# A change to a kernel

A Trainium2 kernel in raw Bass. Each change is traced through the code before it is run; then its result is given, and at the end why.

## The inputs

From the reference program:

~~~python
kernel_name = 'mk_gnn_preln_d4_gnn_r8_5c6352'
~~~

The reference program's inputs, by name, type and shape:

~~~text
x: float32 [3750, 256]
src: int32 [63750]
dst: int32 [63750]
edge_attr_64: float32 [63750, 64]
edge_type_8: int32 [63750]
L0_gnn_conv_weights: float32 [8, 4, 256, 64]
L0_gnn_attn_l: float32 [8, 4, 64]
L0_gnn_attn_r: float32 [8, 4, 64]
L0_gnn_h_bias: float32 [256]
L1_gnn_W: float32 [256, 10]
L1_gnn_bias: float32 [10]
L1_gnn_cluster_emb: float32 [10, 256]
L2_gnn_eps: float32 []
L2_gnn_ee_w1: float32 [64, 256]
L2_gnn_ee_b1: float32 [256]
L2_gnn_ee_w2: float32 [256, 256]
L2_gnn_ee_b2: float32 [256]
L2_gnn_w1: float32 [256, 1024]
L2_gnn_b1: float32 [1024]
L2_gnn_g1: float32 [1024]
L2_gnn_be1: float32 [1024]
L2_gnn_w2: float32 [1024, 1024]
L2_gnn_b2: float32 [1024]
L2_gnn_g2: float32 [1024]
L2_gnn_be2: float32 [1024]
L2_gnn_w3: float32 [1024, 256]
L2_gnn_b3: float32 [256]
L2_gnn_bn_g: float32 [256]
L2_gnn_bn_b: float32 [256]
L3_gnn_gamma: float32 [256]
L3_gnn_beta: float32 [256]
L3_gnn_W_l: float32 [256, 256]
L3_gnn_b_l: float32 [256]
L3_gnn_W_r: float32 [256, 256]
~~~

## The kernel

This version passes the check below. Parts that the changes do not touch are left out, as marked.

~~~python
from contextlib import ExitStack
import concourse.bass as bass
from concourse import mybir
P = 128
F32 = mybir.dt.float32
BF16 = mybir.dt.bfloat16
I32 = mybir.dt.int32
ALU = mybir.AluOpType
ACT = mybir.ActivationFunctionType
AX = mybir.AxisListType.X
DVE = mybir.EngineType.DVE
PE = mybir.EngineType.PE
BIG = 1e30
LN_EPS = 1e-5
class Steps:
    def __init__(self, eng, sem):
        self.eng, self.sem, self.n, self.u, self.per = eng, sem, 0, None, 0
    def __call__(self, ins):
        self.n += 1
        ins.then_inc(self.sem, 1)
        self.eng.wait_ge(self.sem, self.n if self.u is None else self.u * self.per + self.n)
    def enter(self, u, per):
        self.u, self.per, self.first = u, per, self.n
    def leave(self, trips):
        assert self.n - self.first == self.per, (self.n - self.first, self.per)
        self.n, self.u = self.first + trips * self.per, None
def gnn(nc, x, src, dst, edge_attr, edge_type, conv_w, attn_l, attn_r, h_bias, gcn_w, gcn_b, cluster,
        eps, ee_w1, ee_b1, ee_w2, ee_b2, w1, b1, g1, be1, w2, b2, g2, be2, w3, b3, bn_g, bn_b,
        gamma, beta, w_l, b_l, w_r, out):
    N, D = x.shape
    E = src.shape[0]
    R, H, _, DH = conv_w.shape
    RH = R * H
    K = gcn_w.shape[1]
    HID = w1.shape[1]
    ED = edge_attr.shape[1]
# ... lines 37 to 40 left out
    NPAD = NT * P
    LB, LT = 4, 125
    T = LB * LT
    IT = T // 10
    IL = IT // 2
    EFULL = E // P
    ETAIL = E - EFULL * P
    AW = NPAD + 40
    assert D == 2 * P and R * D == 2048 and NT % 2 == 0 and AW >= N + P and T * P >= E and EFULL == T - 2
    PAD_DST = 8000.0
    feat_d = nc.dram_tensor("feat_d", (NPAD, R * D), F32).ap()
    el_d = nc.dram_tensor("el_d", (NPAD, RH), F32).ap()
    y_d = nc.dram_tensor("y_d", (NPAD, K), F32).ap()
    h2_d = nc.dram_tensor("h2_d", (NPAD, D), F32).ap()
    h3_d = nc.dram_tensor("h3_d", (NPAD, D), F32).ap()
    rel_d = nc.dram_tensor("rel_d", (T * P,), BF16).ap()
    with ExitStack() as ctx:
        def sb(name, shape, dt=F32):
            return ctx.enter_context(nc.sbuf_tensor(name, shape, dt))
        def sem(name):
# ... lines 61 to 68 stand in the diff
        BG = sb("BG", [P, 15872])
        DREL = sb("DREL", [P, T + 5])
# ... lines 71 to 77 stand in the diff
        EPSC = sb("EPSC", [P, 1])
        W1A = sb("W1A", [ED + 1, D])
        EW2 = sb("EW2", [P, 2, D])
        GW = sb("GW", [P, 2, K])
        CE = sb("CE", [K, D])
        CW = sb("CW", [P, K])
        GB = sb("GB", [P, K])
        STAT = sb("STAT", [P, 2, 12])
        XST = sb("XST", [P, NT, 6])
        MV = sb("MV", [P, NT, 2])
        RS = sb("RS", [P, NT])
        NB = sb("NB", [P, NT])
        DG = sb("DG", [P, NT])
        COL = sb("COL", [P, 16])
        COL8 = sb("COL8", [P, 4, KH])
        SM = sb("SM", [P, 2, 8])
        YM = sb("YM", [P, 2, 8])
        REP = sb("REP", [LT, 2, LB, H])
        QEC = sb("QEC", [LT, 2, LB, H])
        QC = sb("QC", [LT, 4, LB])
# ... lines 98 to 106 stand in the diff
        ATT = STAGE
        MF, MB, MFN, MBN = (ACF[0:LT, 8192 + 512 * i:8704 + 512 * i] for i in range(4))
        TF, STF = (ACF[0:LT, 10240 + 512 * i:10752 + 512 * i] for i in range(2))
        RELQ = ACF[0:LT, 11264:11520].bitcast(BF16)
        DI, SI, TI = (SLF[0:LT, 512 * i:512 * i + 512].bitcast(I32) for i in range(3))
        DF, SF = (SLF[0:LT, 1536 + 512 * i:2048 + 512 * i] for i in range(2))
        RELF = SLF[0:LT, 0:512]
        TM = HSF[:, 0:T * R].rearrange("p (t r) -> p t r", r=R)
        OHT = HSF[:, 4000:5280].bitcast(BF16).rearrange("p (h q e) -> p h q e", h=2, q=2)
        ELS = HSF[:, 6560:6560 + NT * RH].rearrange("p (t r) -> p t r", r=RH)
        EF, EB, EX = (HSF[0:LT, 2048 * i:2048 * i + 2048].rearrange("p (h n) -> p h n", h=H) for i in range(3))
        HT = BG[:, 0:2 * NPAD].rearrange("p (c n) -> p c n", c=2)
        SA = BG[:, 2 * NPAD:15872]
        ELA = SA[:, 0:T * H]
# ... lines 121 to 134 left out
        OH = OHB[:, :].rearrange("p (k n) -> p k n", k=10)
        EA = AL[:, 0:320].rearrange("p (k n) -> p k n", k=5)
        EAT = AL[0:ED + 1, 320:960].rearrange("p (k n) -> p k n", k=5)
        Y = AL[:, 960:960 + NT * K].rearrange("p (t k) -> p t k", k=K)
        HM = [BG[:, 15104:15616], AL[:, 1260:1772], BG[:, 15616:15872]]
        Z = AL[:, 1260:1260 + NT * K].rearrange("p (t k) -> p t k", k=K)
        ZM = AL[:, 1560:1560 + NT]
        W1S = BG[:, 0:2048].rearrange("p (c n) -> p c n", c=2)
        W2S = BG[:, 2048:10240].rearrange("p (c n) -> p c n", c=KH)
        W3S = BG[:, 10240:12288].rearrange("p (c n) -> p c n", c=KH)
# ... lines 145 to 151 stand in the diff
        HIN = OHB[:, 0:512].rearrange("p (i c n) -> p i c n", i=2, c=2)
        H2R = OHB[:, 512:1024].rearrange("p (i n) -> p i n", i=2)
        WRAW = HSF[:, 0:1024].rearrange("p (w o n) -> p w o n", w=2, o=2)
        WLR = HSF[:, 1024:2048].rearrange("p (w c n) -> p w c n", w=2, c=2)
        HALL = BG[:, 0:NT * D].rearrange("p (t n) -> p t n", n=D)
        HR3 = AL[:, 0:2 * D].rearrange("p (i n) -> p i n", i=2)
        GMR, BTR, BLR = (HSF[:, 2048 + D * i:2048 + D * (i + 1)] for i in range(3))
        S = {}
        def s(name):
# ... lines 161 to 171 stand in the diff
            ins.then_inc(s(name), 1)
            eng.wait_ge(s(name), value)
        def pairs(eng, step=None, per=0):
            assert NJ % 3 == 0
            first = step.n if step else 0
            with eng.Fori(0, NJ // 3) as w:
                for b in range(3):
                    if step:
                        step.enter(3 * w + b, per)
                    yield 3 * w + b
                    if step:
                        assert step.n - first == per
                        step.n = first
            if step:
                step.n, step.u = first + NJ * per, None
# ... lines 187 to 191 left out
        def bc(ap, shape):
            return ap.broadcast_to(shape)
# ... lines 194 to 197 left out
        def _(sp):
# ... lines 199 to 235 left out
            for i in range(2):
                sp.sem_inc(s(f"stage_out{i}"), 16)
# ... lines 238 to 255 left out
            def edge_rows(par, u, last):
                sp.wait_ge(s("ea_used"), IT * par + u + 1)
# ... lines 258 to 276 left out
            sp.wait_ge(s("agg_ps"), 3 * T + 20)
# ... lines 278 to 304 left out
        def _(pool):
            step = Steps(pool, s("pool_steps"))
            step(pool.memset(IDENT[:, :], 0.0))
            pool.affine_select(out=IDENT[:, :], in_=IDENT[:, :], compare_op=ALU.not_equal, fill=1.0, base=0,
                               pattern=[[-1, P]], channel_multiplier=1).then_inc(s("const_ready"), 1)
            pool.iota(IOTA[:, :], pattern=[[1, P]], base=0, channel_multiplier=0,
# ... lines 311 to 355 stand in the diff
            def rstd(l):
                act.wait_ge(s("norm_stats"), l + 1)
# ... lines 358 to 367 left out
                    act.activation(ring(l, t), X[:, t, :], ACT.Relu, scale=RS[:, t:t + 1],
                                   bias=NB[:, t:t + 1]).then_inc(s(f"n{l}_hr"), 1)
# ... lines 370 to 382 stand in the diff
            act.wait_ge(s("e_shift"), 1)
            act.activation(EX, EX, ACT.Exp).then_inc(s("e_exp"), 1)
            act.wait_ge(s("e_exp"), 1)
            act.activation(EF, EX, ACT.Copy).then_inc(s("x_sb"), 1)
            act.activation(EB, EX, ACT.Copy).then_inc(s("x_sb"), 1)
            act.wait_ge(s("alpha_ps"), 1)
            step(act.activation(AL[:, 0:T * H].rearrange("p (b t h) -> p b h t", b=LB, h=H),
                                PS[:, 0:LB, 0:LT * H].rearrange("p b (h t) -> p b h t", h=H), ACT.Copy))
            with act.Fori(0, IL) as w:
                step.enter(w, 4)
                for b in range(2):
                    for h in range(2):
                        t = 10 * (2 * w + b) + 5 * h
                        step(act.activation(ALS[:, h, :], AL[:, bass.ds(t * H, 5 * H)], ACT.Copy))
                        gathered(act, 1, w, b, h)
                        for k in range(5):
                            for q in range(H):
                                v = SLOTS[b][:, 5 * h + k, q * DH:(q + 1) * DH]
                                a = k * H + q
                                last = act.activation(v, v, ACT.Copy, scale=ALS[:, h, a:a + 1])
                            last.then_inc(s("msg_ready"), 1)
                step.leave(IL)
# ... lines 405 to 407 left out
            def edge_hidden(par):
                with act.Fori(0, IT) as u:
# ... lines 410 to 416 stand in the diff
            edge_hidden(0)
            act.wait_ge(s("z_shift"), 1)
            act.activation(Z, Z, ACT.Exp).then_inc(s("z_exp"), 1)
            act.wait_ge(s("z_soft"), 1)
            for q in range(-(-NT // 4)):
                n = min(4, NT - 4 * q)
                act.wait_ge(s("g1_tp"), q + 1)
                act.activation(STRS[q // 5][:, (q % 5) * 4 * P:((q % 5) * 4 + n) * P], PS[0:K, q % 4, 0:n * P],
                               ACT.Copy).then_inc(s("g1_st"), 1)
# ... lines 426 to 468 left out
            with act.Fori(0, NJ) as j:
                for i in range(2):
                    t = 2 * j + i
                    act.wait_ge(s("n3_tp"), t + 1)
                    act.activation(HR3[:, i, :], HALL[:, bass.ds(t, 1), :], ACT.Copy).then_inc(s("n3_hr"), 1)
        @block.tensor
        def _(pe):
            def turn(out_ap, in_ap, k):
                return pe.transpose(out_ap, in_ap, IDENT[0:k, 0:k])
            pe.sem_inc(s("agg_ps"), 20)
# ... lines 479 to 488 left out
            def turn_ring(l, t):
# ... lines 490 to 493 left out
                turn(PS[:, t % 4, P:D], ring(l, t)[:, P:D], P).then_inc(s(f"n{l}_tp"), 1)
# ... lines 495 to 510 left out
            pe.sem_inc(s("tab_ps"), 8)
# ... lines 512 to 542 left out
            for b in range(LB):
                turn(PS[0:H, 4, b * LT:(b + 1) * LT], REP[:, 0, b, :], LT)
                last = turn(PS[0:H, 5, b * LT:(b + 1) * LT], REP[:, 1, b, :], LT)
            last.then_inc(s("rep_ps"), 1)
            for r in range(2):
                pe.wait_ge(s("ends"), r + 1)
                for b in range(LB):
                    turn(PS[0:H, 6, b * LT:(b + 1) * LT], QE[:, 0, b, :], LT)
                    last = turn(PS[0:H, 7, b * LT:(b + 1) * LT], QE[:, 1, b, :], LT)
                last.then_inc(s("ends_ps"), 1)
                pe.wait_ge(s("carry"), r + 1)
                for b in range(LB):
                    turn(PS[0:LT, 4, b * H:(b + 1) * H], CF[:, b * LT:(b + 1) * LT], H)
                    last = turn(PS[0:LT, 5, b * H:(b + 1) * H], CBK[:, b * LT:(b + 1) * LT], H)
                last.then_inc(s("carry_ps"), 1)
            pe.wait_ge(s("alpha_t"), 1)
            for b in range(LB):
# ... lines 560 to 569 stand in the diff
                    elif k % 5 == 0:
# ... lines 571 to 591 stand in the diff
                    for kk in range(2 * q, min(2 * q + 2, 5)):
# ... lines 593 to 630 stand in the diff
                        step_pair(w, False, beside)
# ... lines 632 to 644 stand in the diff
                    turn_ring(1, t)
                if t >= 2:
                    v = t - 2
                    pe.wait_ge(s("n1_ht"), v + 1)
                    for c in range(2):
                        last = pe.matmul(PS[:, 4, v * K:(v + 1) * K], HT[:, c, v * P:(v + 1) * P], GW[:, c, :],
                                         start=(c == 0), stop=(c == 1))
            last.then_inc(s("n1_ps"), 1)
            pe.sem_inc(s("ea_used"), 1)
            pe.wait_ge(s("b1_relu"), 1)
            for f in range(2):
                for c in range(2):
# ... lines 657 to 666 stand in the diff
            for q in range(NQ + 1):
                if q < NQ:
                    if q >= 4:
                        pe.wait_ge(s("g1_st"), q - 3)
                    for t in range(4 * q, min(4 * q + 4, NT)):
                        last = turn(PS[0:K, q % 4, (t % 4) * P:(t % 4 + 1) * P], Z[:, t, :], P)
# ... lines 673 to 678 left out
                        pe.matmul(PS[:, 4 + t % 4, 0:D], STRS[t // 20][:, (t % 20) * P:(t % 20 + 1) * P], CE[:, :],
                                  start=True, stop=True).then_inc(s("g1_mm"), 1)
# ... lines 681 to 690 stand in the diff
                        last = pe.matmul(PS[:, 2 * i, f * P:(f + 1) * P], EW2[:, c, f * P:(f + 1) * P],
                                         HS[:, c, bass.ds((2 * j + i) * P, P)], start=(c == 0), stop=(c == 1))
                last.then_inc(s(f"m_ee{i}"), 1)
            def dense(i, lhs, w, banks, width, to):
                kc = w.shape[1]
                for q in banks:
                    for c in range(kc):
                        last = pe.matmul(PS[:, to + q, 0:width], lhs[:, i, c, :], w[:, c, q * width:(q + 1) * width],
                                         start=(c == 0), stop=(c == kc - 1))
                return last
            def dense1(i, j):
                pe.wait_ge(s(f"m_hin{i}"), j + 1)
                dense(i, HIN, W1S, range(2), 512, 2 * i).then_inc(s(f"m_ps{i}"), 1)
# ... lines 704 to 750 left out
            pe.sem_inc(s("n3_tp"), 2)
            pe.wait_ge(s("w3_sb"), 2)
            def self_turn(j):
                for i in range(2):
                    pe.wait_ge(s("n3_hr"), 2 * j + i + 1)
                    pe.nop(nofuse=True)
                    turn(PS[:, 2 + i, 0:P], HR3[:, i, 0:P], P)
                    turn(PS[:, 2 + i, P:D], HR3[:, i, P:D], P).then_inc(s("n3_tp"), 1)
            def self_product(j):
                for i in range(2):
                    pe.wait_ge(s("n3_ht"), 2 * j + i + 1)
                    pe.wait_ge(s("n3_done"), 2 * j + i + 1)
                    for c in range(2):
# ... lines 764 to 776 stand in the diff
        def _(dve):
            step = Steps(dve, s("dve_steps"))
            tt, ts, stt, cp = dve.tensor_tensor, dve.tensor_scalar, dve.scalar_tensor_tensor, dve.tensor_copy
# ... lines 780 to 783 left out
            step(dve.memset(ONES[:, :], 1.0))
# ... lines 785 to 789 left out
            step(stt(out=STF, in0=SF, scalar=float(R), in1=TF, op0=ALU.mult, op1=ALU.add))
# ... lines 791 to 796 left out
            tt(v3(RELQ), v3(DF), bc(QC[:, 1, :].unsqueeze(2), [LT, LB, P]), ALU.subtract).then_inc(s("relq_ready"), 1)
# ... lines 798 to 804 left out
            cp(REP[:, 1, :, :], bc(v3(DF)[:, :, P - 1:P], [LT, LB, H])).then_inc(s("prep_ready"), 1)
            dve.wait_ge(s("prep_t"), 1)
            dve.wait_ge(s("const_ready"), 3)
            cp(IDXST[:, :], PS[:, 2, 0:T]).then_inc(s("idx_ready"), 1)
            cp(IDXS[:, :], PS[:, 1, 0:T]).then_inc(s("idx_ready"), 1)
# ... lines 810 to 844 left out
            cp(CSR, bc(CSUM.unsqueeze(2), [P, 2, P])).then_inc(s("aw_ready"), 1)
# ... lines 846 to 861 left out
            cp(CW[:, :], PS[:, 6, 0:K]).then_inc(s("tab_free"), 4)
# ... lines 863 to 880 left out
            dve.sem_inc(s("oht_ready"), 2)
            dve.sem_inc(s("er_done"), 2)
# ... lines 883 to 886 left out
            def er_step(u, more):
                for h in range(2):
                    dve.wait_ge(s("er_ps"), 2 * u + h + 1)
                    mine(dve, dve.tensor_reduce(
                        TMP[:, h, :].rearrange("p (k c) -> p k c", k=5),
                        PS[:, h, 0:15 * RH].rearrange("p (k a c) -> p k c a", k=5, a=3), AX, ALU.add),
                        "er_done", 2 * u + h + 3)
                    if more:
                        dst_one_hot(u + 1, h)
                tm = TMP.rearrange("p h (k c) -> p (h k c)", c=RH)
                step(tt(tm.rearrange("p (k h) -> p k h", h=H), tm.rearrange("p (k h) -> p k h", h=H),
                        bc(TM[:, bass.ds(10 * u, 10), :].rearrange("p k r -> p (k r)").unsqueeze(2), [P, 10 * R, H]),
                        ALU.mult))
                step(dve.tensor_reduce(AL[:, bass.ds(10 * u * H, 10 * H)].rearrange("p (k h) -> p k h", h=H),
                                       tm.rearrange("p (k r h) -> p k h r", k=10, h=H), AX, ALU.add))
            for h in range(2):
                dst_one_hot(0, h)
            with dve.Fori(0, IT - 1) as u:
                step.enter(u, 4)
# ... lines 906 to 912 stand in the diff
            DFR, DLR, J, W, KF, KB, KFN, KBN, JN, SFR, SBR = ROWS[0:11]
# ... lines 914 to 921 left out
            step(tt(KF[:, 0:T], W[:, 0:T], J[:, 0:T], ALU.mult))
            step(tt(KB[:, 0:T], W[:, 0:T], J[:, 1:T + 1], ALU.mult))
            step(ts(KFN[:, 0:T], KF[:, 0:T], BIG, -BIG, ALU.mult, ALU.add))
            step(ts(KBN[:, 0:T], KB[:, 0:T], BIG, -BIG, ALU.mult, ALU.add))
            step(ts(JN, J, BIG, -BIG, ALU.mult, ALU.add))
# ... lines 927 to 949 left out
            segment(0, ALU.add, ALU.max, -BIG, MFN, MBN, KFN, KBN, JN)
# ... lines 951 to 953 left out
            segment(1, ALU.mult, ALU.add, 0.0, MF, MB, KF, KB, J)
            step(tt(FS, FS, BS, ALU.add))
            step(tt(FS, FS, EX, ALU.subtract))
            step(dve.reciprocal(FS, FS))
            tt(EX, EX, FS, ALU.mult).then_inc(s("alpha_t"), 1)
            dve.wait_ge(s("alpha_t"), 1)
# ... lines 960 to 971 stand in the diff
                        one_hot(u, 1)
                        _, base = nc.values_load_multi_w_load_instructions(
                            BASE[:, bass.ds(10 * u, 10)], engines=[DVE], min_val=0, max_val=N,
# ... lines 975 to 995 stand in the diff
                if beside:
                    with dve.Fori(0, NJ) as w:
                        step_pair(w, beside)
# ... lines 999 to 1005 stand in the diff
                    dve.wait_ge(s("f0_tp"), t + 1)
                    tt(X[:, t, :], X[:, t, :], PS[:, t % 2, 0:D], ALU.add).then_inc(s("f0_x"), 1)
# ... lines 1008 to 1011 left out
                if t < NT:
                    dve.wait_ge(s("f0_x"), t + 1)
                    tt(X[:, t, :], X[:, t, :], HB, ALU.add).then_inc(s("f0_b"), 1)
# ... lines 1015 to 1019 left out
            for t in range(NT):
                take_turned(1, t)
                tt(X[:, t, :], X[:, t, :], SL[:, t % 10, :], ALU.add).then_inc(s("n1_used"), 1)
            dve.wait_ge(s("n1_used"), NT)
            dve.wait_ge(s("n1_ps"), 1)
            step(tt(Y, PS[:, 4, 0:NT * K].rearrange("p (t k) -> p t k", k=K), bc(CW[:, :].unsqueeze(1), [P, NT, K]),
# ... lines 1026 to 1039 stand in the diff
            step(tt(Z, Z, bc(GB[:, :].unsqueeze(1), [P, NT, K]), ALU.add))
            step(dve.tensor_reduce(ZM, Z, AX, ALU.max))
            tt(Z, Z, bc(ZM.unsqueeze(2), [P, NT, K]), ALU.subtract).then_inc(s("z_shift"), 1)
            dve.wait_ge(s("z_exp"), 1)
            step(dve.tensor_reduce(ZM, Z, AX, ALU.add))
            step(dve.reciprocal(ZM, ZM))
            tt(Z, Z, bc(ZM.unsqueeze(2), [P, NT, K]), ALU.mult).then_inc(s("z_soft"), 1)
            for t in range(NT + 1):
                if t < NT:
                    dve.wait_ge(s("g1_mm"), t + 1)
                    tt(X[:, t, :], X[:, t, :], PS[:, 4 + t % 4, 0:D], ALU.add).then_inc(s("g1_done"), 1)
# ... lines 1051 to 1054 left out
            row_means()
            norm_scale(2)
# ... lines 1057 to 1073 stand in the diff
            def scalars(m, i, name, n):
                dve.wait_ge(s(name), n)
                step(dve.reciprocal(m[:, i, 3:4], m[:, i, 2:3]))
                return stt(out=m[:, i, 4:5], in0=m[:, i, 0:1], scalar=-1.0, in1=m[:, i, 3:4],
# ... lines 1078 to 1084 stand in the diff
                dve.wait_ge(s(f"m_ps{i}"), n)
                step(tt(ZR[:, i, :], PS[:, 2 * i:2 * i + 2, :].rearrange("p a n -> p (a n)"), BR[l], ALU.add))
                dve.nop(nofuse=True)
                dve.bn_stats(STAT[:, i, 0:6], ZR[:, i, 0:512])
                step(dve.bn_stats(STAT[:, i, 6:12], ZR[:, i, 512:1024]))
                dve.nop(nofuse=True)
                mine(dve, dve.bn_aggr(SM[:, i, 0:2], STAT[:, i, 0:12]), f"m_var{i}", n)
                mine(dve, scalars(SM, i, f"m_sqrt{i}", n), f"m_scale{i}", n)
            def dense_out(i, j):
# ... lines 1094 to 1096 left out
                mine(dve, tt(yr, PS[:, 4 + 2 * i, 0:D], B3R, ALU.add), f"m_out{i}", j + 2)
                mine(dve, tt(yr, yr, H2R[:, i, :], ALU.add), f"h2r_free{i}", j + 2)
                dve.nop(nofuse=True)
                step(dve.bn_stats(STAT[:, i, 0:6], yr))
                dve.nop(nofuse=True)
                mine(dve, dve.bn_aggr(YM[:, i, 0:2], STAT[:, i, 0:6]), f"y_var{i}", j + 1)
                step(scalars(YM, i, f"y_sqrt{i}", j + 1))
                step(ts(yr, yr, YM[:, i, 3:4], YM[:, i, 4:5], ALU.mult, ALU.add))
                step(tt(yr, yr, GNR, ALU.mult))
                step(tt(yr, yr, BNR, ALU.add))
# ... lines 1107 to 1113 stand in the diff
            def dense_pair(j, more):
                hidden_stats(1, j, 0)
                mean_factor(j)
                hidden_stats(0, j, 1)
                if more:
                    dense_in(0, j + 1)
                hidden_stats(1, j, 1)
                if more:
# ... lines 1122 to 1137 left out
            for w in range(2):
                cp(WLR[:, w, :, :].rearrange("p c n -> p (c n)"), PS[:, 2 + w, :]).then_inc(s("w3_sb"), 1)
            row_stats(HALL, "n3_in")
            norm_scale(4)
            for q in range(NT // 5):
                dve.wait_ge(s("n3_z"), 5 * q + 5)
                v = HALL[:, 5 * q:5 * q + 5, :]
                step(tt(v, v, bc(GMR.unsqueeze(1), [P, 5, D]), ALU.mult))
                step(tt(v, v, bc(BTR.unsqueeze(1), [P, 5, D]), ALU.add))
                mine(dve, ts(v, v, 0.0, None, ALU.max), "h3_rows", q + 1)
            dve.wait_ge(s("acc_zero"), 2)
            dve.sem_inc(s("n3_done"), 2)
            def self_columns(j):
                for i in range(2):
                    t = 2 * j + i
                    dve.wait_ge(s("n3_tp"), t + 3)
                    mine(dve, cp(HTR[:, i, :, :], PS[:, 2 + i, 0:D].rearrange("p (c n) -> p c n", c=2)), "n3_ht", t + 1)
            def self_add(j):
                for i in range(2):
                    t = 2 * j + i
                    dve.wait_ge(s("n3_ps"), t + 1)
# ... lines 1159 to 1169 stand in the diff
                        tt(X[:, t, :], X[:, t, :], PS[:, t % 8, 0:D], ALU.add).then_inc(s("o_ready"), 1)
_INS = ['x', 'src', 'dst', 'edge_attr_64', 'edge_type_8', 'L0_gnn_conv_weights', 'L0_gnn_attn_l', 'L0_gnn_attn_r',
# ... lines 1172 to 1194 left out
~~~

## The check

Each version is built for the chip and then run in the instruction-level simulator with its race detector on. The run must end, and the outputs must be finite and agree with the reference within bounds. A version can fail by a data race, a semaphore race, a deadlock, NaN or inf, wrong values, a read of memory that it has not written, or a refusal by the build. The simulator fills memory that was never written with NaN and refuses most reads of bytes that still belong to an earlier tile.

## Change 1, to the kernel above

~~~diff
--- before.py
+++ after.py
@@ -61,8 +61,7 @@
             return ctx.enter_context(nc.semaphore(name))
         PS = ctx.enter_context(nc.psum_tensor("PS", [P, 8, 512], F32))
         X = sb("X", [P, NT, D])
-        ACC = sb("ACC", [P, 3, AW])
-        HS = sb("HS", [P, 2, AW])
+        SUMS = sb("SUMS", [P, 5, AW])
         SL = sb("SL", [P, 10, D])
         OHB = sb("OHB", [P, 1280])
         AL = sb("AL", [P, 2048])
@@ -71,7 +70,6 @@
         IDXST = sb("IDXST", [P, T], I32)
         IDXS = sb("IDXS", [P, T], I32)
         BASE = sb("BASE", [1, T], I32)
-        IX = sb("IX", [P, 2, 10], I32)
         IDENT = sb("IDENT", [P, P])
         IOTA = sb("IOTA", [P, P])
         IOTP = sb("IOTP", [P, 2])
@@ -98,9 +96,12 @@
         QI = sb("QI", [LT, 2, LB], I32)
         ALS = sb("ALS", [P, 2, 20])
         ONES = sb("ONES", [P, P])
+        ACC, HS = SUMS[:, 0:3, :], SUMS[:, 3:5, :]
+        AG = SUMS[:, 1:3, :]
+        DEG = SUMS[:, 0, :]
         B2C, B1C, CSUM, CB2, SC2 = COL[:, 0:2], COL[:, 2:4], COL[:, 4:6], COL[:, 6:8], COL[:, 8:9]
-        ACF = ACC[:, :, :].rearrange("p a n -> p (a n)")
-        HSF = HS[:, :, :].rearrange("p a n -> p (a n)")
+        ACF = ACC.rearrange("p a n -> p (a n)")
+        HSF = HS.rearrange("p a n -> p (a n)")
         SLF = SL[:, :, :].rearrange("p a n -> p (a n)")
         WALL = ACF[:, 0:4096].rearrange("p (c n) -> p c n", c=2)
         STAGE = ACF[:, 4096:8192].rearrange("p (i n) -> p i n", i=2)
@@ -145,7 +146,6 @@
         BR = [BG[:, 13312:14336], BG[:, 12288:13312]]
         SLOTS = [SL, BG[:, 10240:12800].rearrange("p (k n) -> p k n", k=10)]
         STRS = [SLF[0:K, 0:20 * P], BG[0:K, 10240:10240 + 10 * P]]
-        ELSL = SLF[:, 0:20 * H].rearrange("p (b k h) -> p b k h", b=2, k=10)
         B3R, GNR, BNR = (BG[:, 14336 + D * i:14336 + D * (i + 1)] for i in range(3))
         ZR = AL[:, :].rearrange("p (i n) -> p i n", i=2)
         H1T = SLF[:, 0:2048].rearrange("p (i c n) -> p i c n", i=2, c=KH)
@@ -161,11 +161,13 @@
             if name not in S:
                 S[name] = sem(name)
             return S[name]
-        EDGE_ORDER = [[("sum", 0)], [("sum", 1), ("hidden", 0)], [("sum", 2)], [("sum", 3), ("hidden", 1)], [],
-                      [("sum", 4), ("hidden", 2)], [("turn", 0)], [], [], []]
+        AGG_BANKS = [0, 1, 3, 7]
+        SAGE_BANKS = [0, 1, 6, 7]
         gath = [sem(f"gathered{k}") for k in range(4)]
         def gathered(eng, g, w, b, h):
             eng.wait_ge(gath[2 * b + h], 5 * 16 * (IL * g + w + 1))
+        def sum_bank(g, t):
+            return (SAGE_BANKS if g == 4 else AGG_BANKS)[t % 4]
         def oh_count(g, u, h):
             return (2 * IT + 1) * (g - 1) + 2 * u + h + 1
         def mine(eng, ins, name, value):
@@ -311,45 +313,41 @@
                       allow_small_or_imprecise_dtypes=True).then_inc(s("const_ready"), 1)
             pool.iota(IOTP[:, :], pattern=[[P, 2]], base=0, channel_multiplier=1,
                       allow_small_or_imprecise_dtypes=True).then_inc(s("const_ready"), 1)
-            def gather(g, table, width, idx):
-                with pool.Fori(0, IL) as w:
-                    step.enter(w, 2)
-                    for b in range(2):
-                        u = 2 * w + b
-                        if g == 0:
-                            pool.wait_ge(s("el_slots"), u + 1)
-                        else:
-                            pool.wait_ge(s("agg_ps"), T * (g - 1) + 10 * u + 10)
-                        step(pool.tensor_copy(IX[:, b, :], idx[:, bass.ds(10 * u, 10)]))
-                        pool.nop(nofuse=True)
-                        for k in range(10):
-                            pool.indirect_dma_start(
-                                ELSL[:, b, k, :] if g == 0 else SLOTS[b][:, k, 0:width], None, table,
-                                bass.IndirectOffsetOnAxis(ap=IX[:, b, k:k + 1], axis=0),
-                            ).then_inc(gath[2 * b + k // 5], 16)
-                    step.leave(IL)
+            def gather(g, table, width):
+                for t in range(T):
+                    if t % 5 == 0:
+                        pool.wait_ge(s("agg_ps"), T * (g - 1) + t + 5)
+                    pool.indirect_dma_start(
+                        SLOTS[t // 10 % 2][:, t % 10, 0:width], None, table,
+                        bass.IndirectOffsetOnAxis(ap=(IDXST if g == 1 else IDXS)[:, t:t + 1], axis=0),
+                    ).then_inc(gath[t // 5 % 4], 16)
+            def gather_el(table):
+                for t in range(T):
+                    pool.indirect_dma_start(
+                        ELA[:, t * H:(t + 1) * H], None, table,
+                        bass.IndirectOffsetOnAxis(ap=IDXST[:, t:t + 1], axis=0),
+                    ).then_inc(gath[t // 5 % 4], 16)
             pool.wait_ge(s("idx_ready"), 2)
             pool.wait_ge(s("el_out"), 16)
-            gather(0, el_d.rearrange("n (r h) -> (n r) h", r=R), H, IDXST)
-            pool.wait_ge(s("el_slots"), IT + 2)
+            gather_el(el_d.rearrange("n (r h) -> (n r) h", r=R))
             pool.wait_ge(s("e_all"), 1)
             pool.memset(ACF[:, 0:8192], 0.0).then_inc(s("acc_zero"), 1)
             for i in range(2):
                 pool.wait_ge(s(f"stage_out{i}"), 16 * (NJ + 1))
-            gather(1, feat_d.rearrange("n (r d) -> (n r) d", r=R), D, IDXST)
+            gather(1, feat_d.rearrange("n (r d) -> (n r) d", r=R), D)
             pool.wait_ge(s("y_out"), 16)
-            gather(2, y_d, K, IDXS)
+            gather(2, y_d, K)
             pool.wait_ge(s("h2_out0"), 16)
             pool.wait_ge(s("h2_out1"), 16)
             pool.wait_ge(s("h2_out2"), 16 * (NT // 5 - 2))
             pool.wait_ge(s("n2_tp"), NT)
-            gather(3, h2_d, D, IDXS)
+            gather(3, h2_d, D)
             for i in range(2):
                 pool.wait_ge(s(f"m_y{i}"), NJ)
                 pool.wait_ge(s(f"m_hin{i}"), NJ)
-            pool.memset(ACC[:, 0:2, :], 0.0).then_inc(s("acc_zero"), 1)
+            pool.memset(AG, 0.0).then_inc(s("acc_zero"), 1)
             pool.wait_ge(s("h3_out"), 16 * (NT // 5))
-            gather(4, h3_d, D, IDXS)
+            gather(4, h3_d, D)
         @block.scalar
         def _(act):
             step = Steps(act, s("act_steps"))
@@ -370,13 +368,6 @@
             norm_ring(0)
             act.wait_ge(s("small_in"), 16 * 15)
             act.activation(B1C, B1C, ACT.Relu).then_inc(s("b1_relu"), 1)
-            act.sem_inc(s("el_slots"), 2)
-            with act.Fori(0, IL) as w:
-                for b in range(2):
-                    for h in range(2):
-                        gathered(act, 0, w, b, h)
-                    act.activation(ELA[:, bass.ds(10 * (2 * w + b) * H, 10 * H)].rearrange("p (k h) -> p k h", h=H),
-                                   ELSL[:, b, :, :], ACT.Copy).then_inc(s("el_slots"), 1)
             act.wait_ge(s("e_ps"), 1)
             step(act.activation(EF, PS[0:LT, 0:H, 0:LB * P], ACT.Copy))
             act.activation(EB, PS[0:LT, 0:H, 0:LB * P], ACT.Copy).then_inc(s("e_sb"), 1)
@@ -410,7 +401,7 @@
                     n = IT * par + u
                     act.wait_ge(s("ea_used"), n + 2)
                     act.activation(EAT[0:ED, 0:4, :], PS[0:ED, 2, :].rearrange("p (k n) -> p k n", k=4), ACT.Copy)
-                    act.activation(EAT[0:ED, 4, :], PS[0:ED, 3, 0:P], ACT.Copy).then_inc(s("ea_t"), 1)
+                    act.activation(EAT[0:ED, 4, :], PS[0:ED, 6, D:D + P], ACT.Copy).then_inc(s("ea_t"), 1)
                     for q in range(3):
                         act.wait_ge(s("hid_ps"), 3 * n + q + 1)
                         act.activation(HM[q], PS[:, 4 + q, 0:512 if q < 2 else D], ACT.Relu).then_inc(s("hid_ready"), 1)
@@ -560,10 +551,19 @@
                 for h in range(H):
                     last = turn(PS[:, b, h * LT:(h + 1) * LT], EX[:, h, b * P:(b + 1) * P], LT)
             last.then_inc(s("alpha_ps"), 1)
-            def edge_sums(g, planes, par=None, beside=None):
+            def edge_sums(g, par=None, beside=None):
+                def hidden_sum(v, k, bank):
+                    kk = k // 2
+                    pe.wait_ge(s("hid_ready"), 3 * v + kk // 2 + 1)
+                    for c in range(2):
+                        o = (kk % 2) * D + c * P
+                        last = pe.matmul(PS[:, bank, D + c * P:D + (c + 1) * P], HM[kk // 2][:, o:o + P],
+                                         OH[:, k, :], start=True, stop=True)
+                    return last
                 def agg(w, b, k):
                     u = 2 * w + b
                     n = T * (g - 1) + 10 * u + k
+                    bank = sum_bank(g, 10 * b + k)
                     rows_in = SLOTS[b]
                     if g == 1:
                         pe.wait_ge(s("msg_ready"), 10 * u + k + 1)
@@ -571,21 +571,27 @@
                         gathered(pe, g, w, b, k // 5)
                     if k % 5 == 0:
                         pe.wait_ge(s("oh_ready"), oh_count(g, u, k // 5))
-                    pe.wait_ge(s("added"), n + 9)
+                    pe.wait_ge(s("added"), n + 7)
+                    if g == 1:
+                        pe.matmul(PS[:, bank, 0:P], ONES[:, :], OH[:, k, :], start=True, stop=True)
                     if g == 2:
-                        pe.matmul(PS[0:K, k % 2, 0:P], rows_in[:, k, 0:K], OH[:, k, :], start=True, stop=True)\
-                            .then_inc(s("agg_ps"), 1)
-                        return
-                    for c in range(planes):
-                        w = ONES[:, :] if c == 2 else rows_in[:, k, c * P:(c + 1) * P]
-                        last = pe.matmul(PS[:, k % 2, c * P:(c + 1) * P], w, OH[:, k, :], start=True, stop=True)
+                        last = pe.matmul(PS[0:K, bank, 0:P], rows_in[:, k, 0:K], OH[:, k, :], start=True, stop=True)
+                    else:
+                        for c in range(2):
+                            o = (c + (1 if g == 1 else 0)) * P
+                            last = pe.matmul(PS[:, bank, o:o + P], rows_in[:, k, c * P:(c + 1) * P], OH[:, k, :],
+                                             start=True, stop=True)
+                    if par is not None and k % 2 == par:
+                        last = hidden_sum(IT * par + u, k, bank)
                     last.then_inc(s("agg_ps"), 1)
-                def net_turn(v, sums):
+                def net_turn(v, after):
                     pe.wait_ge(s("ea_in"), 32 * (v + 1))
-                    pe.wait_ge(s("hs_added"), sums + 1)
+                    if after:
+                        pe.wait_ge(s("hid_ready"), 3 * v)
                     pe.nop(nofuse=True)
                     for kk in range(5):
-                        last = turn(PS[0:ED, 2 + kk // 4, (kk % 4) * P:(kk % 4 + 1) * P], EA[:, kk, :], P)
+                        o = PS[0:ED, 2, kk * P:(kk + 1) * P] if kk < 4 else PS[0:ED, 6, D:D + P]
+                        last = turn(o, EA[:, kk, :], P)
                     last.then_inc(s("ea_used"), 1)
                 def hidden(v, q):
                     pe.wait_ge(s("ea_t"), v + 1)
@@ -593,38 +599,23 @@
                         last = pe.matmul(PS[:, 4 + q, (kk % 2) * D:(kk % 2 + 1) * D], EAT[:, kk, :], W1A[:, :],
                                          start=True, stop=True)
                     last.then_inc(s("hid_ps"), 1)
-                def hidden_sum(u, v, kk, more):
-                    m = 5 * v + kk
-                    pe.wait_ge(s("hid_ready"), 3 * v + kk // 2 + 1)
-                    pe.wait_ge(s("oh_ready"), oh_count(g, u, (2 * kk + par) // 5))
-                    if kk == 1 and more:
-                        pe.wait_ge(s("ea_t"), v + 2)
-                    pe.wait_ge(s("hs_added"), m + (1 if kk == 0 else 0))
-                    for c in range(2):
-                        o = (kk % 2) * D + c * P
-                        last = pe.matmul(PS[:, 7 - 4 * (kk % 2), c * P:(c + 1) * P], HM[kk // 2][:, o:o + P],
-                                         OH[:, 2 * kk + par, :], start=True, stop=True)
-                    last.then_inc(s("hs_ps"), 1)
+                NEXT_HIDDEN = {4: 0, 7: 1, 9: 2}
                 def step_pair(w, end, beside=()):
                     for b in range(2):
-                        u = 2 * w + b
                         for k in range(10):
                             agg(w, b, k)
                             if (b, k) in beside:
                                 beside[b, k](w)
-                            for what, q in EDGE_ORDER[k] if par is not None else []:
-                                v = IT * par + u
-                                if what == "sum":
-                                    hidden_sum(u, v, q, not (end and b == 1))
-                                elif what == "hidden" and not (end and b == 1):
-                                    hidden(v + 1, q)
-                                elif what == "turn" and not end:
-                                    net_turn(v + 2, 5 * v + 4)
+                            if par is not None and not (end and b == 1):
+                                v = IT * par + 2 * w + b + 1
+                                if k == 1:
+                                    net_turn(v, True)
+                                if k in NEXT_HIDDEN:
+                                    hidden(v, NEXT_HIDDEN[k])
                 if par is not None:
-                    net_turn(IT * par, 5 * IT * par)
+                    net_turn(IT * par, par == 1)
                     for q in range(3):
                         hidden(IT * par, q)
-                    net_turn(IT * par + 1, 5 * IT * par)
                 first = NJ if beside else 0
                 if beside:
                     with pe.Fori(0, NJ) as w:
@@ -632,13 +623,13 @@
                 with pe.Fori(first, IL - 1) as w:
                     step_pair(w, False)
                 step_pair(IL - 1, True)
-            edge_sums(1, 3)
+            edge_sums(1)
             pe.wait_ge(s("added"), T + 10)
             for t in range(NT):
                 if t >= 2:
                     pe.wait_ge(s("f0_done"), t - 1)
                 for c in range(3):
-                    last = turn(PS[:, t % 2, c * P:(c + 1) * P], ACC[:, c, t * P:(t + 1) * P], P)
+                    last = turn(PS[:, t % 2, c * P:(c + 1) * P], ACC[:, (c + 1) % 3, t * P:(t + 1) * P], P)
                 last.then_inc(s("f0_tp"), 1)
             for t in range(NT + 2):
                 if t < NT:
@@ -657,10 +648,10 @@
                     last = pe.matmul(PS[:, 6, f:f + 1], EW2[:, c, f * P:(f + 1) * P], B1C[:, c:c + 1],
                                      start=(c == 0), stop=(c == 1))
             last.then_inc(s("cb2_ps"), 1)
-            edge_sums(2, 1, par=0)
+            edge_sums(2, par=0)
             pe.wait_ge(s("added"), 2 * T + 10)
             for t in range(NT):
-                last = turn(PS[:, 0, t * K:(t + 1) * K], ACC[0:K, 0, t * P:(t + 1) * P], K)
+                last = turn(PS[:, 0, t * K:(t + 1) * K], ACC[0:K, 1, t * P:(t + 1) * P], K)
             last.then_inc(s("f1_tp"), 1)
             NQ = -(-NT // 4)
             pe.wait_ge(s("z_soft"), 1)
@@ -681,10 +672,9 @@
             for t in range(NT):
                 turn_ring(2, t)
             pe.wait_ge(s("n2_ht"), NT)
-            edge_sums(3, 2, par=1)
+            edge_sums(3, par=1)
             pe.wait_ge(s("mlp_in"), 16 * 6)
             pe.wait_ge(s("added"), 3 * T + 10)
-            pe.wait_ge(s("hs_added"), T + 1)
             def edge_part(i, j):
                 for f in range(2):
                     for c in range(2):
@@ -764,13 +754,13 @@
                         last = pe.matmul(PS[:, 4 + i, 0:D], HTR[:, i, c, :], WLR[:, 1, c, :],
                                          start=(c == 0), stop=(c == 1))
                     last.then_inc(s("n3_ps"), 1)
-            edge_sums(4, 2, beside={(0, 3): self_turn, (0, 8): self_product})
+            edge_sums(4, beside={(0, 3): self_turn, (0, 8): self_product})
             for t in range(NT):
                 pe.wait_ge(s("o_mean"), t // 5 + 1)
                 if t >= 8:
                     pe.wait_ge(s("o_ready"), t - 7)
                 for c in range(2):
-                    last = pe.matmul(PS[:, t % 8, 0:D], ACC[:, c, t * P:(t + 1) * P], WLR[:, 0, c, :],
+                    last = pe.matmul(PS[:, t % 8, 0:D], AG[:, c, t * P:(t + 1) * P], WLR[:, 0, c, :],
                                      start=(c == 0), stop=(c == 1))
                 last.then_inc(s("o_ps"), 1)
         @block.vector
@@ -906,7 +896,8 @@
                 er_step(u, True)
                 step.leave(IT - 1)
             er_step(IT - 1, False)
-            dve.wait_ge(s("el_slots"), IT + 2)
+            for k in range(4):
+                dve.wait_ge(gath[k], 16 * T // 4)
             step(tt(AL[:, 0:T * H], AL[:, 0:T * H], ELA, ALU.add))
             stt(out=AL[:, 0:T * H], in0=AL[:, 0:T * H], scalar=0.2, in1=AL[:, 0:T * H], op0=ALU.mult, op1=ALU.max)\
                 .then_inc(s("e_all"), 1)
@@ -960,12 +951,16 @@
             step(dve.memset(ACF[:, 8192:3 * AW], 0.0))
             dve.wait_ge(s("acc_zero"), 1)
             dve.sem_inc(s("added"), 10)
-            def edge_adds(g, parts, planes, par=None, beside=None):
+            def edge_adds(g, par=None, beside=None):
                 def one_hot(u, h):
                     k = slice(5 * (h % 2), 5 * (h % 2) + 5)
                     mine(dve, tt(OH[:, k, :], bc(IOTA[:, :].unsqueeze(1), [P, 5, P]),
                                  bc(DREL[:, bass.ds(10 * u + 5 * h, 5)].unsqueeze(2), [P, 5, P]), ALU.is_equal),
                          "oh_ready", oh_count(g, u, h))
+                def add(base, bank, part, first, planes, o):
+                    a = SUMS[0:part, first:first + planes, bass.ds(base, P)]
+                    v = PS[0:part, bank, o:o + planes * P].rearrange("p (a n) -> p a n", a=planes)
+                    return tt(a, a, v, ALU.add)
                 def step_pair(w, beside=()):
                     for b in range(2):
                         u = 2 * w + b
@@ -975,21 +970,21 @@
                             skip_runtime_bounds_check_because="clamped to N when it was computed")
                         for k in range(10):
                             n = T * (g - 1) + 10 * u + k
+                            bank = sum_bank(g, 10 * b + k)
+                            hid = par is not None and k % 2 == par
                             dve.wait_ge(s("agg_ps"), n + 21)
                             dve.wait_ge(s("added"), n + 10)
-                            a = ACC[0:parts, 0:planes, bass.ds(base[k], P)]
-                            tt(a, a, PS[0:parts, k % 2, 0:planes * P].rearrange("p (a n) -> p a n", a=planes),
-                               ALU.add).then_inc(s("added"), 1)
+                            if g == 1:
+                                last = add(base[k], bank, P, 0, 3, 0)
+                            elif g == 2:
+                                last = add(base[k], bank, K, 1, 1, 0)
+                                if hid:
+                                    last = add(base[k], bank, P, 3, 2, D)
+                            else:
+                                last = add(base[k], bank, P, 1, 4 if hid else 2, 0)
+                            last.then_inc(s("added"), 1)
                             if (b, k) in beside:
                                 beside[b, k](w)
-                            for what, kk in EDGE_ORDER[k] if par is not None else []:
-                                if what == "sum":
-                                    m = 5 * (IT * par + u) + kk
-                                    dve.wait_ge(s("hs_ps"), m + 1)
-                                    dve.wait_ge(s("hs_added"), m + 1)
-                                    a = HS[:, :, bass.ds(base[2 * kk + par], P)]
-                                    hv = PS[:, 7 - 4 * (kk % 2), 0:D].rearrange("p (a n) -> p a n", a=2)
-                                    tt(a, a, hv, ALU.add).then_inc(s("hs_added"), 1)
                             if k == 6:
                                 one_hot(u, 2)
                 one_hot(0, 0)
@@ -999,7 +994,7 @@
                 with dve.Fori(NJ if beside else 0, IL) as w:
                     step_pair(w)
                 dve.wait_ge(s("added"), T * g + 10)
-            edge_adds(1, P, 3)
+            edge_adds(1)
             dve.wait_ge(s("hb_in"), 16)
             for t in range(NT + 1):
                 if t < NT:
@@ -1026,14 +1021,13 @@
                     ALU.add))
             tt(Y, Y, bc(DG[:, :].unsqueeze(2), [P, NT, K]), ALU.mult).then_inc(s("y_ready"), 1)
             dve.wait_ge(s("y_ready"), 1)
-            step(dve.memset(ACC[0:K, 0, :], 0.0))
-            step(dve.memset(HS[:, :, :], 0.0))
+            step(dve.memset(ACC[0:K, 1, :], 0.0))
+            step(dve.memset(HS, 0.0))
             step(dve.memset(EAT[ED:ED + 1, :], 1.0))
             dve.wait_ge(s("cb2_ps"), 1)
             step(tt(CB2, PS[:, 6, 0:2], B2C, ALU.add))
             step(ts(SC2, SC2, 2.0, None, ALU.add))
-            dve.sem_inc(s("hs_added"), 1)
-            edge_adds(2, K, 1, par=0)
+            edge_adds(2, par=0)
             dve.wait_ge(s("f1_tp"), 1)
             step(tt(Z, PS[:, 0, 0:NT * K].rearrange("p (t k) -> p t k", k=K), Y, ALU.add))
             step(tt(Z, Z, bc(DG[:, :].unsqueeze(2), [P, NT, K]), ALU.mult))
@@ -1057,17 +1051,16 @@
             for t in range(NT):
                 dve.wait_ge(s("n2_tp"), t + 1)
                 for c in range(2):
-                    last = ts(ACC[:, c, t * P:(t + 1) * P], PS[:, t % 4, c * P:(c + 1) * P], SC2, CB2[:, c:c + 1],
+                    last = ts(AG[:, c, t * P:(t + 1) * P], PS[:, t % 4, c * P:(c + 1) * P], SC2, CB2[:, c:c + 1],
                               ALU.mult, ALU.add)
                 last.then_inc(s("n2_ht"), 1)
             dve.wait_ge(s("n2_ht"), NT)
             for c in range(2):
-                step(stt(out=ACC[:, c, 0:NPAD], in0=ACC[:, 2, 0:NPAD], scalar=B2C[:, c:c + 1], in1=ACC[:, c, 0:NPAD],
+                step(stt(out=AG[:, c, 0:NPAD], in0=DEG[:, 0:NPAD], scalar=B2C[:, c:c + 1], in1=AG[:, c, 0:NPAD],
                          op0=ALU.mult, op1=ALU.add))
-            step(dve.memset(ACC[:, 0:2, NPAD:AW], 0.0))
-            edge_adds(3, P, 2, par=1)
+            step(dve.memset(AG[:, :, NPAD:AW], 0.0))
+            edge_adds(3, par=1)
             dve.wait_ge(s("mlp_in"), 16 * 6)
-            dve.wait_ge(s("hs_added"), T + 1)
             for i in range(2):
                 dve.sem_inc(s(f"m_out{i}"), 1)
                 dve.sem_inc(s(f"h2r_free{i}"), 1)
@@ -1078,7 +1071,7 @@
                            op0=ALU.mult, op1=ALU.mult)
             def dense_in(i, j):
                 dve.wait_ge(s(f"m_ee{i}"), j + 1)
-                mine(dve, tt(HIN[:, i, :, :], ACC[:, 0:2, bass.ds((2 * j + i) * P, P)],
+                mine(dve, tt(HIN[:, i, :, :], AG[:, :, bass.ds((2 * j + i) * P, P)],
                              PS[:, 2 * i, 0:D].rearrange("p (c n) -> p c n", c=2), ALU.add), f"m_hin{i}", j + 1)
             def hidden_stats(i, j, l):
                 n = 2 * j + l + 1
@@ -1107,7 +1100,7 @@
                 xt = X[:, bass.ds(2 * j + i, 1), :].rearrange("p a d -> p (a d)")
                 step(stt(out=xt, in0=yr, scalar=0.0, in1=xt, op0=ALU.max, op1=ALU.add))
             def mean_factor(j):
-                a = ACC[:, 2:3, bass.ds(2 * j * P, 2 * P)]
+                a = SUMS[:, 0:1, bass.ds(2 * j * P, 2 * P)]
                 step(ts(a, a, 1.0, None, ALU.max))
                 dve.nop(nofuse=True)
                 step(dve.reciprocal(a, a))
@@ -1159,11 +1152,11 @@
                     xt = X[:, bass.ds(t, 1), :].rearrange("p a d -> p (a d)")
                     mine(dve, tt(xt, xt, PS[:, 4 + i, 0:D], ALU.add), "n3_done", t + 3)
                     mine(dve, tt(xt, xt, BLR, ALU.add), "n3_x", t + 1)
-            edge_adds(4, P, 2, beside={(0, 5): self_columns, (1, 2): self_add})
+            edge_adds(4, beside={(0, 5): self_columns, (1, 2): self_add})
             for q in range(NT // 5 + 1):
                 if q < NT // 5:
                     v = ACC[:, :, 5 * q * P:5 * (q + 1) * P]
-                    tt(v[:, 0:2], v[:, 0:2], bc(v[:, 2:3], [P, 2, 5 * P]), ALU.mult).then_inc(s("o_mean"), 1)
+                    tt(v[:, 1:3], v[:, 1:3], bc(v[:, 0:1], [P, 2, 5 * P]), ALU.mult).then_inc(s("o_mean"), 1)
                 if q >= 1:
                     for t in range(5 * q - 5, 5 * q):
                         dve.wait_ge(s("o_ps"), t + 1)
~~~

### Trace

1. The diff, in order.
- Memory: `ACC` [P,3,AW] and `HS` [P,2,AW] become views of `SUMS` [P,5,AW]. `IX` and `ELSL` go. `AG` is planes 1-2 and `DEG` is plane 0.
- Schedule: `EDGE_ORDER` goes. `AGG_BANKS` [0,1,3,7], `SAGE_BANKS` [0,1,6,7] and `sum_bank` come.
- Pool: gathers are unrolled over `t` and index `IDXST`/`IDXS` directly. `gather_el` writes `ELA` without slots. The acc memset covers `AG`.
- Scalar: the `el_slots` loop goes. The fifth EA chunk is read from bank 6, columns D:D+P, instead of bank 3.
- PE: `agg` has four banks and waits `added` at n+7. `hidden_sum` folds into `agg`. `net_turn` loses its wait on `hs_added` and may wait on `hid_ready`. Turns run one step ahead.
- PE: the plane order for the turns and for the final products changes.
- DVE: it waits on `gath` before `e_all`. One or two adds per tile go through `SUMS`. The `hs_added` and `hs_ps` waits and `dve.sem_inc(s("hs_added"), 1)` go, and plane indices shift.

2. Sizes. `R * D == 2048` and D=256 give R=8. NJ%3 with the groups of five rows fits NT=30, so NPAD=3840 and AW=3880. T=500, IT=50, IL=25. `SUMS` holds the same five planes as `ACC` plus `HS`, and `IX` is freed, so space does not grow.

3. Do the unrolled gathers count right? Tiles t=0..4 increment gath[0], 5..9 gath[1], 10..14 gath[2], 15..19 gath[3], and t=20 returns to gath[0]. `gathered` uses `2 * b + h`, the same mapping. Group 0 gives each semaphore 125*16=2000. DVE waits `16 * T // 4` = 2000. Group 1, w=0 waits 80*26=2080, which is 2000 plus five DMAs. The 500 unthrottled el gathers have only the full-total wait, and Pool waits `e_all`, which follows it, before group 1. No partial wait can be met by a foreign increment.

4. Can a gather overwrite a slot still in use? PE starts `agg_ps` at 20. At t=20 Pool waits 25 in group 1, so five tiles (0..4) are finished, exactly the slots of t=20..24. At t=250 it waits 255, so 235 tiles (through 234) are finished and slots 230..234 are free. At t=495 it waits 500, so tiles through 479 are finished. Group 2, t=0 waits 505: 485 tiles finished, through 484, which frees the slots of 480..484. The index tables are covered by `idx_ready` 2.

5. Sum banks. Tile 20w+10b+k has bank index (10b+k)%4, since 20 is a multiple of 4. `added` starts at 10 and PE waits n+7, which is n-3 additions, so tile n-4, the last user of that bank, is added. At n=4 the wait is 11, so tile 0 is added. At n=499 it is 506, so tile 495 is added. DVE waits `agg_ps` n+21, that is n+1 finished tiles. These waits close the four-bank rotation.

6. Columns. Group 1 puts degree at 0:128 and features at 128:384, and DVE adds planes 0..2 from column 0. Group 2 puts K rows at 0:128 and hidden at 256:512, added to plane 1 and planes 3-4. Group 3 adds four planes from column 0 to planes 1..4 on odd k. The f0 turn reads `ACC[:, (c + 1) % 3, ...]`: planes 1, 2, 0, so degree stays at c=2. The layout agrees.

7. OH reuse. `one_hot(u, 2)` at k=6 overwrites slots 0..4 after DVE has waited for tile k=6. `last.then_inc(s("agg_ps"), 1)` now follows the hidden matmuls too, so their reads are covered.

8. Steady state of the edge network. `net_turn(v, True)` waits `hid_ready` 3v, so Scalar has finished bank 6 of v-1 before the turn writes bank 6 D:D+P. For v=1 that is 3, for v=25 it is 75, for v=49 it is 147. `hidden(v, 2)` waits `ea_t` v+1, so Scalar has read the turned chunk before bank 6 0:D is written. The turns made for par=0 are v=0, then 1..49. This closes for v>=1.

9. First trip, v=0, in group 2. The removed line was `pe.wait_ge(s("hs_added"), sums + 1)`, with sums=0: a wait for 1. The removed DVE increment stood after `step(dve.memset(HS...))`, `step(dve.memset(EAT[ED:ED + 1, :], 1.0))` and `step(tt(CB2, PS[:, 6, 0:2], B2C, ALU.add))`. Does anything replace that order? `net_turn(IT * par, par == 1)` passes after=False for par=0, so its only wait is `ea_in` 32, a DMA count. The SP side waits `ea_used` 1, given by PE itself just after `n1_ps`. Part of the SP code is left out, but DVE's last printed signal to another engine before these operations is `y_ready`, before all the memsets; `dve_steps` is the engine's own counter. Even an SP wait for y would not cover them.

10. Follow EAT. `hidden(0, 0)` multiplies `EAT[:, kk, :]`, ED+1 rows, including row ED, which only the DVE memset fills with ones. It waits `ea_t` 1. Scalar gives `ea_t` after waiting `ea_used` 2, which PE gives, and after writing rows 0:ED. That chain runs PE, Scalar, PE and contains no DVE event after the memset. The first DVE signal after it is `oh_ready` from `one_hot`, which PE awaits only in `agg`, after `net_turn` and all three `hidden` calls. So PE's read of row ED is unordered with DVE's write. The DVE has memsets of 3880 and 7760 elements per partition in front of it, and the Trainium skill gives a memset one cycle per element at 0.96 GHz, roughly 12 us, so the read can easily come first.

11. Follow bank 6. PE writes `PS[:, 6, f:f + 1]` and raises `cb2_ps`; DVE then reads `PS[:, 6, 0:2]`. PE's `net_turn(0, False)` writes `PS[0:ED, 6, D:D + P]` with no wait for that read, and later `hidden(0, 2)` writes `PS[:, 6, 0:D]` over the very columns. The latter has again only `ea_t` 1 before it. The PSUM page of the Trainium skill makes simultaneous access to one bank and quadrant by two engines a collision even at different columns. This is a second unordered pair, overlapping bytes included.

12. Could a hang come earlier? PE's waits at v=0 are all met by SP, Scalar and itself; DVE's `cb2_ps` wait is met by PE. At par=1, `net_turn(50, True)` waits `hid_ready` 150, which Scalar's fifty trips give. No cycle appears. Operands in the new code are SBUF and PSUM views of the former kinds, and Pool touches no PSUM.

13. Weighing: the gathers, bank rotation and plane renumbering hold. The removed `hs_added` gate was also the only printed order between DVE's setup for group 2 and PE's first network step. The unordered read of EAT row ED is met first among PE's reads, with the bank 6 overlap beside it; a stale row could also give wrong values, but the race detector should speak first. The forecast is a data race.

Verdict before the run: it fails with a data race (chance of passing: 6 in 100).

### Result

The version failed with a data race.

~~~text
PsumBankConflict: PSUM bank conflict (core 0): PE WRITE(PS) and the earlier DVE READ(PS) both use PSUM bank 6, partitions 0-31, and nothing orders them: the earlier instruction is DVE instruction #1593 and engine PE is only synchronized with DVE instructions through #1589.
Prior Instruction I-13328 : DVE TensorTensor wait:S[cb2_ps]>=1 out=[dt.float32@COL_set+6:[[16, 128], [1, 2]]] in=[dt.float32@PS_set+3072:[[4096, 128], [1, 2]], dt.float32@COL_set:[[16, 128], [1, 2]]] op=AluOpType.add  update:S[dve_steps]++1
Current Instruction I-10260 :  PE Matmult out=[dt.float32@PS_set+3328:[[4096, 64], [1, 128]]] in=[dt.float32@IDENT_set:[[128, 128], [1, 128]], dt.float32@AL_set+256:[[2048, 128], [1, 64]]] start_tensor_calc=True stop_tensor_calc=True is_transpose=True tile_size=(128, 64) tile_position=(0, 0)  update:S[ea_used]++1
~~~

## Trying a fix

Step 11 found it: the message's PE write is the bank 6 transpose of `net_turn(0, False)`; its DVE read is the `CB2` add, instruction #1593, while PE is synchronized only through #1589. Restoring the `hs_added` handoff also orders step 10's `EAT` row and later bank 6 writes.

~~~diff
--- before.py
+++ after.py
@@ -589,4 +589,6 @@
                     if after:
                         pe.wait_ge(s("hid_ready"), 3 * v)
+                    else:
+                        pe.wait_ge(s("hs_added"), 1)
                     pe.nop(nofuse=True)
                     for kk in range(5):
@@ -1028,4 +1030,5 @@
             step(tt(CB2, PS[:, 6, 0:2], B2C, ALU.add))
             step(ts(SC2, SC2, 2.0, None, ALU.add))
+            dve.sem_inc(s("hs_added"), 1)
             edge_adds(2, par=0)
             dve.wait_ge(s("f1_tp"), 1)
~~~

The increment follows the completed `CB2` and `EAT` steps, and PE waits for it before its first turn. PE has already raised `cb2_ps`, so no waiting cycle forms. One semaphore with one increment returns. At par=1, `n2_ht` and `hid_ready` supply the order. The remaining risk is a later fault that the first one hid, chiefly in left-out lines or the new banks of group 4; the printed waits there appear to hold. Chance of passing: 85 in 100.

The patched version passed the check.

The pass confirms that the restored `hs_added` handoff orders PE's first network turn after DVE's setup; no run tested either hunk alone, and the patched version was not run on a chip. It cures the fault and keeps the new layout and banks. It gives up overlap of the first turn with that setup. The increment could stand directly after the `CB2` step, since `SC2` is not read by PE.

## Why change 1 failed

The deciding rule is on the Trainium skill's PSUM page: two engines may not access one bank and quadrant at once, even at different columns. Before the change, the first turn wrote banks 2 and 3 and waited for 1 on `hs_added`, behind DVE's setup.

A chip can be harmed too: a timed overlap raises `PSUM_COLLISION`, and a colliding reader can get wrong data. `hidden(0, 2)` could also overwrite the columns of the read, and `hidden` could read row ED of `EAT` before its memset.

The trace in hindsight. The forecast was right. Steps 9 and 11 decided it, and both hold. The arithmetic recounts: 2000 and 2080 in step 3, 496 additions at 506 in step 5, 11640 elements or about 12.1 us in step 10. Step 13 put the `EAT` read first "among PE's reads" with bank 6 "beside it"; the turn comes before every `hidden` call in PE's order, and its bank conflict was the one reported. The `EAT` race was real by the code, and the patched version lacks it, since the increment of `hs_added` follows that memset. The pass also supports the bank rotation and gathers of steps 3 to 8 in the simulator. Step 9 leaned on partly unprinted SP code but reasoned around it.

To carry over. When a change removes a semaphore that counted loop work, check what its initial increment and first-trip wait also ordered: here the setup writes and a PSUM read in the bank to which the first turn was moved.
